# A change to a kernel

A Trainium2 kernel in raw Bass. Each change is traced through the code before it is run; then its result is given, and at the end why.

## The inputs

From the reference program:

~~~python
kernel_name = 'mk_cond_seq_d2_seqx_r8_9f6b7b'
~~~

The reference program's inputs, by name, type and shape:

~~~text
x: float32 [128, 32, 128]
cond_1024: float32 [128, 128]
L0_cond_Wqkv: float32 [128, 384]
L0_cond_bqkv: float32 [384]
L0_cond_Wproj: float32 [128, 128]
L0_cond_bproj: float32 [128]
L0_cond_W1: float32 [128, 512]
L0_cond_b1: float32 [512]
L0_cond_W2: float32 [512, 128]
L0_cond_b2: float32 [128]
L0_cond_Wt: float32 [128, 768]
L0_cond_bt: float32 [768]
L0_cond_g1: float32 [128]
L0_cond_be1: float32 [128]
L0_cond_g2: float32 [128]
L0_cond_be2: float32 [128]
L1_cond_norm1_w: float32 [128]
L1_cond_film1_w: float32 [128, 256]
L1_cond_film1_b: float32 [256]
L1_cond_q_w: float32 [128, 128]
L1_cond_q_b: float32 [128]
L1_cond_k_w: float32 [128, 128]
L1_cond_k_b: float32 [128]
L1_cond_v_w: float32 [128, 128]
L1_cond_v_b: float32 [128]
L1_cond_proj_w: float32 [128, 128]
L1_cond_proj_b: float32 [128]
L1_cond_norm2_w: float32 [128]
L1_cond_film2_w: float32 [128, 256]
L1_cond_film2_b: float32 [256]
L1_cond_mlp_w1: float32 [128, 512]
L1_cond_mlp_b1: float32 [512]
L1_cond_mlp_w2: float32 [512, 128]
L1_cond_mlp_b2: float32 [128]
~~~

## The kernel

This version passes the check below. Parts that the changes do not touch are left out, as marked.

~~~python
from contextlib import ExitStack
import concourse.bass as bass
from concourse import mybir
F32 = mybir.dt.float32
ALU = mybir.AluOpType
ACT = mybir.ActivationFunctionType
AX_X = mybir.AxisListType.X
P = 128
D = 128
NB = 128
L = 32
H, HD = 16, 8
FF = 512
NC = FF // P
TB = P // L
NT = NB * L // P
TG = 4
NG = NT // TG
GB = TG * TB
GN = TG * P
HQ = 4
VW = HD + 1
OW = H * VW
# ... lines 24 to 28 left out
W_AT, W_ALL = {}, 0
# ... lines 30 to 32 left out
C_NAMES = [("bt", 6), ("g1", 1), ("be1", 1), ("g2", 1), ("be2", 1), ("bq", 1), ("bk", 1), ("bv", 1), ("b1_0", NC),
           ("n1", 1), ("n2", 1), ("f1b", 2), ("f2b", 2), ("q1b", 1), ("k1b", 1), ("v1b", 1), ("b1_1", NC)]
C_AT, C_ALL = {}, 0
# ... lines 36 to 39 left out
def build(nc, x, cond, weights, columns, rows, out):
    with ExitStack() as ctx:
# ... lines 42 to 47 left out
        X = sb("X", [P, NT, D])
# ... lines 49 to 59 left out
        ident, mask, minus_half = (
            sb("ident", [P, P]), sb("mask", [P, P]), sb("minus_half", [P, TG]))
        kind = sb("kind", [P, 3, 4 * NG])
        stats, mv = sb("stats", [P, TG, 6]), sb("mv", [P, TG, 2])
        v_sb, mk, rstd, shift = (sb(n, [P, 2, TG]) for n in ("v_sb", "mk", "rstd", "shift"))
        sqm = sb("sqm", [P, TG])
        xhat = sb("xhat", [P, 2, GN])
        hA, h = sb("hA", [P, 2, GN]), sb("h", [P, 2, GN])
        Qs = sb("Qs", [P, 2, GN])
        Vs = sb("Vs", [P, 2, TG * OW])
# ... lines 70 to 75 left out
        PT = sb("PT", [P, TG, GN])
        rden, On, OTs = sb("rden", [P, 2, 2 * H]), sb("On", [P, 2, GN]), sb("OTs", [P, 2, GN])
        xg, yG, gb = sb("xg", [P, 2, GN]), sb("yG", [P, GN]), sb("gb", [P, GN])
        max1, nmax1 = sb("max1", [P, TG]), sb("nmax1", [P, 2, TG])
        den1, rden1 = sb("den1", [P, 2, TG]), sb("rden1", [P, TG])
        gT = Qx[:, :, :, :, :].rearrange("p v (n b) a t -> p v n (b a t)", n=NC)
        bank = [ctx.enter_context(nc.psum_tensor(f"bank{i}", [P, 512], F32)) for i in range(8)]
        hT_ps, y_ps = bank[0], bank[1]
        x_in = [sem(f"x_in{i}") for i in range(5)]
        cond_in, col_in, row_in, wt_in, wrest_in, wmlp_in = (sem(n) for n in ("cond_in", "col_in", "row_in", "wt_in", "wrest_in", "wmlp_in"))
# ... lines 86 to 92 left out
        stats_done, mv_done, v_ready, rstd_ready = sem("stats_done"), sem("mv_done"), sem("v_ready"), sem("rstd_ready")
        pool_chain, dve_chain = sem("pool_chain"), sem("dve_chain")
        xhat_ready, hT_ready, hA_ready, h_ready = (
            sem(n) for n in ("xhat_ready", "hT_ready", "hA_ready", "h_ready"))
# ... lines 97 to 102 left out
        s_copied = sem("s_copied")
        s_ready, smax_ready, st_ready, pt_ready, pv_done = (
            sem(n) for n in ("s_ready", "smax_ready", "st_ready", "pt_ready", "pv_done"))
        s_used = [sem(f"s_used{i}") for i in range(2)]
# ... lines 107 to 110 left out
        u_ready, g_ready = sem("u_ready"), sem("g_ready")
        out_done = sem("out_done")
        def w(name, i=0, n=D):
            at = W_AT[name][0] + i * n
            return W[:, at:at + n]
        def c(name, i=0):
            at = C_AT[name][0] + i
            return col[:, at:at + 1]
        def r(name):
            return row[:, R_NAMES.index(name), :]
        def by_tile(ap):
            return ap.rearrange("p (t d) -> p t d", t=TG)
        def by_seq(ap):
            return ap.rearrange("p (b t) -> p b t", t=L)
        def wait(eng, s, n):
            if not isinstance(n, int) or n > 0:
                eng.wait_ge(s, n)
        def group_steps(eng, step, first=1, turns=3):
            for g in range(first):
                step(g, g % 2)
            with eng.Fori(0, turns) as i:
                step(i * 2 + first, first % 2)
                step(i * 2 + first + 1, (first + 1) % 2)
            for g in range(first + 2 * turns, NG):
                step(g, g % 2)
        def known(g, low, high):
            return not isinstance(g, int) or low <= g < high
        def x_group(gg):
            if isinstance(gg, int):
                g = gg % NG
                return slice(g * TG, (g + 1) * TG)
            return bass.ds(((gg) % NG) * TG, TG)
        def x_tile(gg, t):
            if isinstance(gg, int):
                return slice((gg % NG) * TG + t, (gg % NG) * TG + t + 1)
            return bass.ds((gg % NG) * TG + t, 1)
        def seqs(gg):
            if isinstance(gg, int):
                return slice(gg * GB, (gg + 1) * GB)
            return bass.ds(gg * GB, GB)
        def one(gg):
            return slice(gg, gg + 1) if isinstance(gg, int) else bass.ds(gg, 1)
        block = ctx.enter_context(nc.Block())
        @block.sync
        def _(sp):
# ... lines 156 to 158 left out
            sp.dma_start(X[:, 0:TG, :], xv[:, 0:TG, :]).then_inc(x_in[0], 16)
            lo, hi = W_AT["Wt"][0], W_AT["Wproj"][0]
            sp.dma_start(W[:, lo:hi], weights[:, lo:hi]).then_inc(wt_in, 16)
            for g in range(1, 4):
                sp.dma_start(X[:, TG * g:TG * (g + 1), :], xv[:, TG * g:TG * (g + 1), :]).then_inc(x_in[g], 16)
            sp.dma_start(X[:, 4 * TG:, :], xv[:, 4 * TG:, :]).then_inc(x_in[4], 16)
            def spread_q(g, p):
                wait(sp, s_ready, 4 * g - 4)
# ... lines 167 to 169 left out
            def spread_v(g, p, k):
                sp.wait_ge(qkv_moved, 2 * g + 2)
                wait(sp, pv_done, 4 * g - 4)
                sp.dma_start(values_d[p].rearrange("(t x) w -> x t w", x=P),
                             Vs[:, p, :].rearrange("p (t w) -> p t w", t=TG)).then_inc(v_stored[p], 16)
# ... lines 175 to 187 left out
            def spread_gates(n, i, tiles):
                for b in range(TB):
                    sp.dma_start(gate[L * b:L * (b + 1), tiles, D * i:D * (i + 1)],
                                 src[b:b + 1, tiles, D * i:D * (i + 1)].broadcast_to([L, tiles.stop - tiles.start, D])).then_inc(gates_in[n], 16)
# ... lines 192 to 204 left out
            for g in range(NG):
                sp.wait_ge(x_updated, 3 * NG + 2 + g)
                sp.dma_start(ov[:, x_group(g), :], X[:, x_group(g), :]).then_inc(out_done, 16)
            sp.wait_ge(out_done, 16 * NG)
        @block.gpsimd
        def _(pool):
# ... lines 211 to 215 left out
            def power(gg, p):
                pool.wait_ge(v_ready, gg + 1)
                wait(pool, xhat_ready, gg - 1)
                pool.tensor_tensor(rstd[:, p, :], v_sb[:, p, :], minus_half[:, :], ALU.pow).then_inc(pool_chain, 1)
                pool.wait_ge(pool_chain, gg + 2)
                pool.tensor_tensor(shift[:, p, :], mk[:, p, :], rstd[:, p, :], ALU.mult).then_inc(rstd_ready, 1)
            def add_shift(gg, p, phase=0, g=-1):
                pool.wait_ge(hA_ready, gg + 1)
                if phase == 0:
                    wait(pool, qkv_ready, 3 * (g + 1))
                elif phase == 2:
                    pool.wait_ge(qkv1_ready, 3 * (g + 1))
                else:
                    pool.wait_ge(u_ready, NC * ((phase // 2) * NG + g + 1))
                pool.tensor_tensor(by_seq(h[:, p, :]), by_seq(hA[:, p, :]),
                                   B[:, seqs(gg)].unsqueeze(2).broadcast_to([P, GB, L]), ALU.add).then_inc(h_ready, 1)
            def subtract_max(g, t):
                tile = 4 * g + t
                pool.wait_ge(smax_ready, tile + 1)
                pool.tensor_tensor(by_seq(Ss[:, 1, :]), by_seq(Sc[:, :]),
                                   smax[:, 1, :].unsqueeze(2).broadcast_to([P, TB * HQ, L]),
                                   ALU.subtract).then_inc(s_used[1], 1)
            def keep(phase, g, p):
                gg = phase * NG + g
                bias = r(["bproj0", "b2_0", "bproj1", "b2_1"][phase]).unsqueeze(1).broadcast_to([P, TG, D])
                wait(pool, x_updated, gg)
                if phase < 2:
                    wait(pool, xg_ready, gg)
                    pool.tensor_tensor(by_tile(gb[:, :]), gate[:, x_group(g), D * phase:D * (phase + 1)], bias,
                                       ALU.mult).then_inc(gb_ready, 1)
                    pool.wait_ge(gb_ready, gg + 1)
                    pool.tensor_tensor(by_tile(xg[:, p, :]), by_tile(gb[:, :]), X[:, x_group(g), :],
                                       ALU.add).then_inc(xg_ready, 1)
                else:
                    pool.tensor_tensor(by_tile(xg[:, p, :]), X[:, x_group(g), :], bias, ALU.add).then_inc(xg_ready, 1)
            def add_gated(phase, g, p):
                gg = phase * NG + g
                pool.wait_ge(y_used, gg + 2)
                at = x_group(g) if isinstance(g, int) else bass.ds((gg + NG) % NG * TG, TG)
                pool.tensor_tensor(X[:, at, :], by_tile(yG[:, :]), by_tile(xg[:, p, :]), ALU.add).then_inc(x_updated, 1)
# ... lines 256 to 259 left out
            pool.wait_ge(ab_ready, 1)
            add_shift(0, 0)
            pool.memset(Vx[:, 1, :, :, :], 0.0).then_inc(zeros_ready, 1)
            add_shift(1, 1)
            power(2, 0)
            pool.memset(yG[:, :], 0.0).then_inc(x_updated, 1)
            subtract_max(0, 1)
            def attention0(g, p):
                add_shift(g + 2, p, 0, g)
                if known(g, 1, NG):
                    if p == 1:
                        pool.wait_ge(gates_in[1], 16 * TB)
                    keep(0, g, p)
                subtract_max(g, 3)
                power(g + 3, 1 - p)
                first = isinstance(g, int) and g == 0
                if not first:
                    add_gated(0, g - 1, 1 - p)
                if known(g, 0, NG - 1):
                    subtract_max(g + 1, 1)
                if first:
                    for i in range(5):
                        pool.wait_ge(x_in[i], 16)
# ... lines 283 to 290 stand in the diff
                add_shift(2 * NG + g + 2, p, 2, g)
            def mlp(phase):
                def step(g, p):
                    gg = phase * NG + g
                    first = isinstance(g, int) and g == 0
                    if phase == 1 or known(g, 0, 6):
                        add_shift(gg + 2, p, phase, g)
                    if phase == 1 or known(g, 0, 5):
                        power(gg + 3, 1 - p)
                    if phase == 1 and first:
                        pool.wait_ge(gates_in[2], 16 * TB)
                        add_gated(0, 7, 1)
                    elif phase == 1:
                        add_gated(1, g - 1, 1 - p)
                    keep(phase, g, p)
                return step
            group_steps(pool, attention0)
            group_steps(pool, mlp(1))
            group_steps(pool, attention1)
            group_steps(pool, mlp(3), turns=2)
        @block.vector
        def _(dve):
            links = [0]
# ... lines 314 to 329 left out
            link(dve.tensor_reduce(r_sums[:, :], ident[:, :].rearrange("p (n d) -> p n d", d=HD), AX_X, ALU.add))
            link(dve.tensor_reduce(r_mask[:, :], r_sums[:, :].rearrange("p (a r) -> p r a", a=HQ), AX_X, ALU.add))
            def row_stats(gg, tiles=range(TG)):
                for t in tiles:
                    last = dve.bn_stats(stats[:, t, :], X[:, x_tile(gg, t), :])
                if tiles[-1] == TG - 1:
                    last.then_inc(stats_done, 1)
            def aggregate(gg, p):
                for t in range(TG):
                    last = dve.bn_aggr(mv[:, t, :], stats[:, t, :])
                last.then_inc(mv_done, 1)
                dve.wait_ge(mv_done, gg + 1)
                wait(dve, rstd_ready, gg - 1)
                dve.scalar_tensor_tensor(out=sqm[:, :], in0=mv[:, :, 0], scalar=kind[:, 0, one(gg)], in1=mv[:, :, 0],
                                         op0=ALU.mult, op1=ALU.mult).then_inc(dve_chain, 1)
                dve.tensor_scalar(mk[:, p, :], mv[:, :, 0], kind[:, 1, one(gg)], None, ALU.mult)
                dve.wait_ge(dve_chain, gg + 1)
                dve.scalar_tensor_tensor(out=v_sb[:, p, :], in0=sqm[:, :], scalar=kind[:, 2, one(gg)], in1=mv[:, :, 1],
                                         op0=ALU.add, op1=ALU.add).then_inc(v_ready, 1)
            def modulate(gg, p, stats_of=None):
                if stats_of is not None:
                    dve.wait_ge(stats_done, stats_of + 1)
                dve.wait_ge(hT_ready, gg + 1)
# ... lines 353 to 359 stand in the diff
                    dve.reciprocal(rden1[:, :], den1[:, p, :]).then_inc(rden1_ready, 1)
                    dve.wait_ge(rden1_ready, g + 1)
                dve.wait_ge(y_ready, gg + 1)
                if phase < 2:
                    dve.wait_ge(x_updated, gg + 1)
                    dve.tensor_tensor(by_tile(yG[:, :]), by_tile(y_ps[:, :]), gate[:, x_group(g), D * phase:D * (phase + 1)],
                                      ALU.mult).then_inc(y_used, 1)
                elif phase == 2:
                    dve.wait_ge(xg_ready, gg + 1)
                    for t in range(TG):
                        last = dve.scalar_tensor_tensor(
                            out=X[:, x_tile(g, t), :], in0=y_ps[:, P * t:P * (t + 1)], scalar=rden1[:, t:t + 1],
                            in1=xg[:, p, P * t:P * (t + 1)], op0=ALU.mult, op1=ALU.add)
# ... lines 373 to 379 stand in the diff
                    dve.wait_ge(s_ready, 4 * g + t + 1)
                    S = bank[4]
                else:
                    dve.wait_ge(s_copied, 2 * g + t // 2 + 1)
                    S = Sc
                dve.tensor_reduce(smax[:, t % 2, :], by_seq(S[:, :]), AX_X, ALU.max).then_inc(smax_ready, 1)
            def subtract_max(g, t):
                dve.wait_ge(smax_ready, 4 * g + t + 1)
                dve.tensor_tensor(by_seq(Ss[:, 0, :]), by_seq(bank[4][:, :]),
                                  smax[:, 0, :].unsqueeze(2).broadcast_to([P, TB * HQ, L]),
                                  ALU.subtract).then_inc(s_used[0], 1)
            def turn(g, t):
                dve.wait_ge(s_used[t % 2], 2 * g + t // 2 + 1)
                wait(dve, pt_ready, 4 * g + t - 1)
                dve.transpose(St[:, t % 2, :], Ss[:, t % 2, :]).then_inc(st_ready, 1)
            def o_bank(half):
                return bank[6 + half][:, 0:2 * OW].rearrange("p (n w) -> p n w", w=VW)
            def invert_sums(g, half):
                dve.wait_ge(pv_done, 4 * g + 2 * half + 2)
                dve.reciprocal(rden[:, half, :].unsqueeze(2), o_bank(half)[:, :, HD:VW]).then_inc(rden_ready, 1)
            def normalise(g, p, half):
                dve.wait_ge(rden_ready, 2 * g + half + 1)
                if half == 0:
                    wait(dve, ot_ready, g - 1)
# ... lines 404 to 415 stand in the diff
                dve.wait_ge(x_in[gg], 16)
                row_stats(gg)
                dve.wait_ge(stats_done, gg + 1)
                aggregate(gg, gg % 2)
            dve.wait_ge(condT_ready, 1)
            dve.tensor_copy(cT[:, :], bank[1][:, 0:NB]).then_inc(ct_ready, 1)
            first_stats(0)
            dve.wait_ge(exp_c, 1)
            link(dve.tensor_scalar(sT[:, :], eT[:, :], 1.0, None, ALU.add))
            link(dve.reciprocal(eT[:, :], sT[:, :]))
            dve.tensor_tensor(sT[:, :], cT[:, :], eT[:, :], ALU.mult).then_inc(y_used, 1)
            dve.wait_ge(col_in, 16)
            for n, (name, i) in enumerate((("bt", 1), ("bt", 4), ("f1b", 0), ("f2b", 0))):
                dve.tensor_scalar(one_plus[:, n:n + 1], c(name, i), 1.0, None, ALU.add)
            link(dve.tensor_scalar(q_bias[:, :], c("bq"), SCALE0, None, ALU.mult))
            dve.wait_ge(x_in[1], 16)
            row_stats(1)
            def film0(phase, g_, be, sh):
                dve.wait_ge(film_ready, phase + 1)
                at = slice(phase * NB, (phase + 1) * NB)
                scale_ps = bank[6][:, (2 * phase + 1) * NB:(2 * phase + 2) * NB]
                shift_ps = bank[6][:, 2 * phase * NB:(2 * phase + 1) * NB]
                link(dve.tensor_scalar(t_mul[:, :], scale_ps, one_plus[:, phase:phase + 1], c(be), ALU.add, ALU.mult))
                dve.tensor_scalar(A[:, at], scale_ps, one_plus[:, phase:phase + 1], c(g_), ALU.add, ALU.mult)
                dve.scalar_tensor_tensor(out=B[:, at], in0=shift_ps, scalar=c("bt", sh), in1=t_mul[:, :],
                                         op0=ALU.add, op1=ALU.add).then_inc(ab_ready, 1)
            film0(0, "g1", "be1", 0)
            dve.tensor_scalar(k_bias[:, :], r_mask[:, :], c("bk"), None, ALU.mult).then_inc(bias_ready, 1)
            dve.wait_ge(ab_ready, 1)
            modulate(0, 0)
            dve.wait_ge(stats_done, 2)
            aggregate(1, 1)
# ... lines 448 to 452 left out
            dve.tensor_copy(bcol[:, 0, :], c("bv").broadcast_to([D, D]))
            dve.tensor_copy(bcol[:, 1, :], c("v1b").broadcast_to([D, D]))
# ... lines 455 to 459 left out
            for phase, (n_, f) in ((2, ("n1", "f1b")), (3, ("n2", "f2b"))):
                at = slice(phase * NB, (phase + 1) * NB)
                scale_ps = bank[7][:, (2 * phase - 4) * NB:(2 * phase - 3) * NB]
                shift_ps = bank[7][:, (2 * phase - 3) * NB:(2 * phase - 2) * NB]
                dve.tensor_scalar(A[:, at], scale_ps, one_plus[:, phase:phase + 1], c(n_), ALU.add, ALU.mult)
                last = dve.tensor_scalar(B[:, at], shift_ps, c(f, 1), None, ALU.add)
# ... lines 466 to 476 left out
            def attention0(g, p):
                first = isinstance(g, int) and g == 0
                modulate(g + 2, p)
                if not first:
# ... lines 481 to 483 left out
                if not first:
                    normalise(g - 1, 1 - p, 1)
                subtract_max(g, 2)
                row_stats(g + 3, (0, 1))
                turn(g, 2)
                row_stats(g + 3, (2, 3))
                dve.wait_ge(stats_done, g + 4)
                row_max(g, 3)
                aggregate(g + 3, 1 - p)
                invert_sums(g, 0)
                turn(g, 3)
                if known(g, 0, NG - 1):
                    row_max(g + 1, 0)
                normalise(g, p, 0)
                if known(g, 0, NG - 1):
                    subtract_max(g + 1, 0)
                if not first:
                    if p == 1:
                        dve.wait_ge(gates_in[1], 16 * TB)
                    update(0, g - 1, 1 - p)
                if known(g, 0, NG - 1):
                    turn(g + 1, 0)
                    row_max(g + 1, 1)
                if first:
                    dve.wait_ge(gates_in[0], 16 * TB)
            def mlp(phase):
                def step(g, p):
                    gg = phase * NG + g
                    if isinstance(g, int) and g == 0:
                        if phase == 1:
                            dve.wait_ge(gates_in[2], 16 * TB)
                            invert_sums(7, 1)
                            normalise(7, 1, 1)
                        else:
                            softmax1(7, 1)
                            update(2, 6, 0)
                    if phase < 3 or not isinstance(g, int) or g < 5:
                        row_stats(gg + 3)
                        modulate(gg + 2, p, gg + 3)
                        aggregate(gg + 3, 1 - p)
                    elif g < 6:
                        modulate(gg + 2, p)
                    if isinstance(g, int) and g == 0:
                        update(phase - 1, 7, 1)
                    else:
                        update(phase, g - 1, 1 - p)
# ... lines 530 to 549 stand in the diff
            lo, hi = W_AT["Wproj"][0], W_AT["W1_0"][0]
            act.dma_start(W[:, lo:hi], weights[:, lo:hi]).then_inc(wrest_in, 16)
            act.wait_ge(consts_ready, 1)
            act.activation(warm[:, :], minus_half[:, 0:1], ACT.Exp)
            act.wait_ge(ct_ready, 1)
            act.activation(eT[:, :], cT[:, :], ACT.Exp, scale=-1.0).then_inc(exp_c, 1)
# ... lines 556 to 562 stand in the diff
                last.then_inc(xhat_ready, 1)
            def move_q(g, p, k):
                act.wait_ge(qkv_ready, 3 * g + 1)
                wait(act, q_spread[p], 16 * HQ * k)
                act.activation(Qs[:, p, :], bank[2][:, :], ACT.Identity, bias=q_bias[:, :], scale=SCALE0).then_inc(qkv_moved, 1)
            def move_k(g, p, copies=range(HQ)):
                act.wait_ge(qkv_ready, 3 * g + 2)
                wait(act, s_ready, 4 * g - 4)
                for q in copies:
                    last = act.activation(Kx[:, p, q, :], bank[3][:, :], ACT.Identity, bias=k_bias[:, q:q + 1],
                                          scale=r_mask[:, q:q + 1])
                    last.then_inc(kx_ready, 1)
            def move_v(g, p, k):
                act.wait_ge(qkv_ready, 3 * g + 3)
                wait(act, v_stored[p], 16 * k)
                vs = Vs[:, p, :].rearrange("p (n w) -> p n w", w=VW)
                act.activation(vs[:, :, 0:HD], bank[2][:, :].rearrange("p (n d) -> p n d", d=HD),
                               ACT.Copy).then_inc(qkv_moved, 1)
            def exps(g, t):
                tile = 4 * g + t
                act.wait_ge(st_ready, tile + 1)
                wait(act, pv_done, tile - 3)
                act.activation(PT[:, t, :], St[:, t % 2, :], ACT.Exp).then_inc(pt_ready, 1)
            def copy_scores(g, t):
                act.wait_ge(s_ready, 4 * g + t + 1)
                wait(act, s_used[1], 2 * g + t // 2)
                act.activation(Sc[:, :], bank[5][:, :], ACT.Copy).then_inc(s_copied, 1)
            def move_o(g, p):
                act.wait_ge(ot_ready, g + 1)
                act.activation(OTs[:, p, :], bank[1][:, :], ACT.Copy).then_inc(ot_moved, 1)
            def gelus(m, p):
                for n in range(NC):
                    act.wait_ge(u_ready, NC * m + n + 1)
                    bias = c("b1_0" if m_layer[0] == 0 else "b1_1", n)
                    act.activation(gT[:, p, n, :], bank[2 + n][:, :], ACT.Gelu, bias=bias).then_inc(g_ready, 1)
            m_layer = [0]
            apply(0, 0)
            apply(1, 1)
            act.wait_ge(bias_ready, 1)
            act.dma_start(W[:, hi:], weights[:, hi:]).then_inc(wmlp_in, 16)
# ... lines 603 to 605 left out
            apply(2, 0)
# ... lines 607 to 609 left out
            def attention0(g, p, k):
                first = isinstance(g, int) and g == 0
                if known(g, 0, NG - 1):
                    move_k(g + 1, 1 - p, (0, 1))
                exps(g, 1)
                if known(g, 0, NG - 1):
                    move_k(g + 1, 1 - p, (2, 3))
                copy_scores(g, 3)
                exps(g, 2)
                if known(g, 0, NG - 1):
                    move_v(g + 1, 1 - p, k if p == 0 else k + 1)
                if not first:
                    move_o(g - 1, 1 - p)
                exps(g, 3)
                apply(g + 3, 1 - p)
                if known(g, 0, NG - 1):
                    copy_scores(g + 1, 1)
                    exps(g + 1, 0)
                if known(g, 0, NG - 2):
                    move_q(g + 2, p, k + 1)
            attention0(0, 0, 0)
            with act.Fori(0, 2) as i:
                attention0(i * 2 + 1, 1, i)
                attention0(i * 2 + 2, 0, i + 1)
            for g in range(5, NG):
                attention0(g, g % 2, g // 2)
            def mlp(phase):
# ... lines 637 to 650 stand in the diff
            def exps1(g, p):
                act.wait_ge(sm1_ready, g + 1)
                act.wait_ge(x_updated, 2 * NG + g)
                for t in range(TG):
                    last = act.activation(St[:, p, P * t:P * (t + 1)], Ss[:, p, P * t:P * (t + 1)], ACT.Exp,
                                          scale=SCALE1, bias=nmax1[:, p, t:t + 1], accum_out=den1[:, p, t:t + 1])
                last.then_inc(p1_ready, 1)
            def move_p1(g, p):
                act.wait_ge(p1T_ready, g + 1)
                act.activation(PT[:, p, :], bank[6][:, :], ACT.Copy).then_inc(p1T_moved, 1)
            def move_qkv1(g, p, which):
                act.wait_ge(qkv1_ready, 3 * g + which + 1)
                if which == 0:
                    act.activation(Qs[:, p, :], bank[2][:, :], ACT.Identity, bias=c("q1b")).then_inc(qkv1_moved, 1)
                elif which == 1:
                    act.activation(Kx[:, p, 0, :], bank[3][:, :], ACT.Identity, bias=c("k1b")).then_inc(qkv1_moved, 1)
                else:
                    act.activation(Vs[:, p, 0:GN], bank[4][:, :], ACT.Copy).then_inc(qkv1_moved, 1)
            def attention1(g, p):
                first = isinstance(g, int) and g == 0
                if not first:
                    exps1(g - 1, 1 - p)
                move_qkv1(g, p, 0)
                move_qkv1(g, p, 1)
# ... lines 675 to 681 stand in the diff
        @block.tensor
        def _(pe):
            pe.wait_ge(consts_ready, 1)
            pe.wait_ge(cond_in, 16)
            pe.transpose(bank[1][:, 0:NB], c_tok[:, :], ident[:, :]).then_inc(condT_ready, 1)
            def rows_T(gg, p):
                pe.wait_ge(xhat_ready, gg + 1)
                wait(pe, hA_ready, gg)
                for t in range(TG):
                    last = pe.transpose(hT_ps[:, P * t:P * (t + 1)], xhat[:, p, P * t:P * (t + 1)], ident[:, :])
                last.then_inc(hT_ready, 1)
            pe.wait_ge(y_used, 1)
            pe.wait_ge(wt_in, 16)
            for n, i in enumerate((0, 1)):
                last = pe.matmul(bank[6][:, n * NB:(n + 1) * NB], w("Wt", i), sT[:, :], start=True, stop=True)
            last.then_inc(film_ready, 1)
            rows_T(0, 0)
            pe.wait_ge(ab_ready, 1)
            for n, i in enumerate((3, 4)):
                pe.matmul(bank[6][:, (n + 2) * NB:(n + 3) * NB], w("Wt", i), sT[:, :], start=True, stop=True)
            for n, i in enumerate((2, 5)):
                last = pe.matmul(bank[4][:, n * D:(n + 1) * D], sT[:, :], w("Wt", i), start=True, stop=True)
# ... lines 704 to 709 stand in the diff
                pe.matmul(bank[2][:, :], w("Wqkv", 0), h[:, p, :], start=True, stop=True).then_inc(qkv_ready, 1)
            def keys0(g, p):
                wait(pe, kx_ready, HQ * g)
                pe.matmul(bank[3][:, :], w("Wqkv", 1), h[:, p, :], start=True, stop=True).then_inc(qkv_ready, 1)
            def values0(g, p):
                pe.wait_ge(qkv_moved, 2 * g + 1)
                for t in range(TG):
                    last = pe.matmul(bank[2][:, P * t:P * (t + 1)], h[:, p, P * t:P * (t + 1)], w("Wqkv", 2),
                                     start=True, stop=True)
                last.then_inc(qkv_ready, 1)
            def scores0(g, p, t):
                tile = 4 * g + t
                if t % 2 == 0:
                    wait(pe, s_used[0], 2 * g + t // 2)
                else:
                    wait(pe, s_copied, 2 * g + t // 2)
                for b in range(TB):
                    at = P * t + L * b
                    last = pe.matmul(bank[4 + t % 2][:, P * b:P * (b + 1)], Qx[:, p, TB * t + b, :, :].rearrange("p a t -> p (a t)"), Kx[:, p, :, at:at + L],
                                     start=True, stop=True)
                last.then_inc(s_ready, 1)
            def weigh0(g, p, t):
                tile = 4 * g + t
                pe.wait_ge(pt_ready, tile + 1)
                if t % 2 == 0:
                    wait(pe, o_used, 2 * g - 1 + t // 2)
                for q in range(HQ):
                    for b in range(TB):
                        at = (t % 2) * OW + q * HQ * VW
                        last = pe.matmul(bank[6 + t // 2][L * b:L * (b + 1), at:at + HQ * VW],
# ... lines 740 to 742 left out
            def output_T(g, p):
                pe.wait_ge(o_used, 2 * g + 2)
                pe.wait_ge(y_used, g + 1)
                for t in range(TG):
                    last = pe.transpose(bank[1][:, P * t:P * (t + 1)], On[:, p, P * t:P * (t + 1)], ident[:, :])
                last.then_inc(ot_ready, 1)
            def project0(g, p):
                pe.wait_ge(ot_moved, g + 1)
                for t in range(TG):
                    last = pe.matmul(y_ps[:, P * t:P * (t + 1)], OTs[:, p, P * t:P * (t + 1)], w("Wproj"),
# ... lines 753 to 764 left out
            pe.matmul(bank[5][:, 2 * D:3 * D], bcol[:, 0, :], w("Wproj"), start=True, stop=True)
            pe.matmul(bank[5][:, 3 * D:4 * D], bcol[:, 1, :], w("proj1"), start=True, stop=True).then_inc(fold_ready, 1)
            pe.wait_ge(q_spread[0], 16 * HQ)
            pe.wait_ge(kx_ready, HQ)
            scores0(0, 0, 0)
            queries0(1, 1)
            pe.wait_ge(rows_ready, 1)
            scores0(0, 0, 1)
            def attention0(g, p, k):
                first = isinstance(g, int) and g == 0
                rows_T(g + 2, p)
                scores0(g, p, 2)
                if known(g, 0, NG - 1):
                    keys0(g + 1, 1 - p)
                pe.wait_ge(v_spread[p], 16 * HQ * (k + 1))
                weigh0(g, p, 0)
                scores0(g, p, 3)
                if known(g, 0, NG - 1):
                    values0(g + 1, 1 - p)
                if not first:
                    output_T(g - 1, 1 - p)
                weigh0(g, p, 1)
                if known(g, 0, NG - 1):
# ... lines 788 to 793 stand in the diff
                    scores0(g + 1, 1 - p, 1)
                if known(g, 0, NG - 2):
                    queries0(g + 2, p)
                weigh0(g, p, 2)
                weigh0(g, p, 3)
            attention0(0, 0, 0)
            with pe.Fori(0, 2) as i:
                attention0(i * 2 + 1, 1, i)
# ... lines 802 to 824 stand in the diff
                pe.wait_ge(h_ready, 2 * NG + g + 1)
                wait(pe, qkv1_moved, 3 * g)
                pe.matmul(bank[2][:, :], w("q1"), h[:, p, :], start=True, stop=True).then_inc(qkv1_ready, 1)
                pe.matmul(bank[3][:, :], w("k1"), h[:, p, :], start=True, stop=True).then_inc(qkv1_ready, 1)
                for t in range(TG):
                    last = pe.matmul(bank[4][:, P * t:P * (t + 1)], h[:, p, P * t:P * (t + 1)], wvp[:, :],
                                     start=True, stop=True)
                last.then_inc(qkv1_ready, 1)
            def scores1(g, p):
                pe.wait_ge(qkv1_moved, 3 * g + 2)
                wait(pe, s1_masked, g)
                for t in range(TG):
                    at = slice(P * t, P * (t + 1))
                    last = pe.matmul(bank[7][:, at], Qs[:, p, at], Kx[:, p, 0, at], start=True, stop=True)
                last.then_inc(s1_ready, 1)
            def probs_T(g, p):
                pe.wait_ge(p1_ready, g + 1)
                for t in range(TG):
                    last = pe.transpose(bank[6][:, P * t:P * (t + 1)], St[:, p, P * t:P * (t + 1)], ident[:, :])
                last.then_inc(p1T_ready, 1)
            def values1(g, p):
                pe.wait_ge(p1T_moved, g + 1)
                pe.wait_ge(x_updated, 2 * NG + g + 1)
                for t in range(TG):
                    at = slice(P * t, P * (t + 1))
                    last = pe.matmul(y_ps[:, at], PT[:, p, at], Vs[:, p, at], start=True, stop=True)
                last.then_inc(y_ready, 1)
            def mlp(phase):
                def step(g, p):
                    gg = phase * NG + g
# ... lines 855 to 865 stand in the diff
                        down(phase, g - 1, 1 - p)
                    elif phase == 1:
                        project0(7, 1)
                    else:
# ... lines 870 to 891 stand in the diff
           L1_cond_v_w, L1_cond_v_b, L1_cond_proj_w, L1_cond_proj_b, L1_cond_norm2_w, L1_cond_film2_w,
           L1_cond_film2_b, L1_cond_mlp_w1, L1_cond_mlp_b1, L1_cond_mlp_w2, L1_cond_mlp_b2):
    import numpy as np
    import concourse.bacc as bacc
    from concourse.bass_utils import run_bass_kernel_spmd
    def by_a(m):
        return m.reshape(m.shape[:-1] + (HQ, HQ, HD)).swapaxes(-3, -2).reshape(m.shape)
    def chunks(m):
        return m.reshape(-1, P, m.shape[-1]).swapaxes(0, 1).reshape(P, -1)
    wqkv = np.asarray(L0_cond_Wqkv).reshape(D, 3, D)
    bqkv = np.asarray(L0_cond_bqkv).reshape(3, D)
    bt = np.asarray(L0_cond_bt).reshape(6, D)
    ws = {"Wt": L0_cond_Wt, "film1": L1_cond_film1_w, "film2": L1_cond_film2_w, "Wproj": L0_cond_Wproj,
          "v1": L1_cond_v_w, "proj1": L1_cond_proj_w, "Wqkv": by_a(wqkv).reshape(D, 3 * D), "W1_0": L0_cond_W1,
          "W2_0": chunks(np.asarray(L0_cond_W2)), "q1": L1_cond_q_w, "k1": L1_cond_k_w, "W1_1": L1_cond_mlp_w1,
          "W2_1": chunks(np.asarray(L1_cond_mlp_w2))}
    cs = {"bt": bt, "g1": L0_cond_g1, "be1": L0_cond_be1, "g2": L0_cond_g2, "be2": L0_cond_be2, "bq": by_a(bqkv[0]),
          "bk": by_a(bqkv[1]), "bv": bqkv[2], "b1_0": L0_cond_b1, "n1": L1_cond_norm1_w, "n2": L1_cond_norm2_w,
          "f1b": L1_cond_film1_b, "f2b": L1_cond_film2_b, "q1b": L1_cond_q_b, "k1b": L1_cond_k_b, "v1b": L1_cond_v_b,
          "b1_1": L1_cond_mlp_b1}
    rs = {"gate0": bt[2], "gate1": bt[5], "bproj0": L0_cond_bproj, "b2_0": L0_cond_b2, "bproj1": L1_cond_proj_b,
          "b2_1": L1_cond_mlp_b2}
# ... lines 914 to 926 left out
~~~

## The check

Each version is built for the chip and then run in the instruction-level simulator with its race detector on. The run must end, and the outputs must be finite and agree with the reference within bounds. A version can fail by a data race, a semaphore race, a deadlock, NaN or inf, wrong values, a read of memory that it has not written, or a refusal by the build. The simulator fills memory that was never written with NaN and refuses most reads of bytes that still belong to an earlier tile. The race detector takes semaphore waits and drains, with what follows from them, as order. Queue order serves between TensorE's matmuls and transposes, except in the row-tile case below; on another engine it does not order a compute instruction's write after an earlier compute instruction's read, whatever the distance. It also counts as data races, when nothing orders them, two engines on one PSUM bank and 32-partition quadrant, reads included; two matmuls from different row tiles of one tiling mode into one bank and quadrant; and two Pool instructions in which different Q7 cores both read or both write the same 16 partitions, the cores being counted from each operand's start partition. A wait on an engine's compute instruction covers its earlier compute instructions. Most reads of SBUF or PSUM bytes last written under another tensor's name are refused, padding included.

## Change 1, to the kernel above

~~~diff
--- before.py
+++ after.py
@@ -283,8 +283,18 @@
                     pool.wait_ge(gates_in[0], 16 * TB)
                     pool.wait_ge(rows_ready, 1)
                     keep(0, g, p)
+            def scale_rows(gg, p):
+                pool.wait_ge(rstd_ready, gg + 1)
+                if isinstance(gg, int) and gg == 2 * NG + 3:
+                    pool.wait_ge(hT_ready, gg)
+                else:
+                    pool.wait_ge(hT_ready, gg - 1)
+                at = x_group(gg % NG) if isinstance(gg, int) else bass.ds(gg % NG * TG, TG)
+                pool.tensor_tensor(by_tile(xhat[:, p, :]), X[:, at, :],
+                                   rstd[:, p, :].unsqueeze(2).broadcast_to([P, TG, D]), ALU.mult).then_inc(xhat_ready, 1)
             def attention1(g, p):
                 power(2 * NG + g + 3, 1 - p)
+                scale_rows(2 * NG + g + 3, 1 - p)
                 if isinstance(g, int) and g == 0:
                     add_gated(1, 7, 1)
                 keep(2, g, p)
@@ -353,7 +363,7 @@
                 wait(dve, h_ready, gg - 1)
                 dve.tensor_tensor(by_seq(hA[:, p, :]), by_seq(hT_ps[:, :]),
                                   A[:, seqs(gg)].unsqueeze(2).broadcast_to([P, GB, L]), ALU.mult).then_inc(hA_ready, 1)
-            def update(phase, g, p):
+            def update(phase, g, p, y=y_ps):
                 gg = phase * NG + g
                 if phase == 2:
                     dve.wait_ge(p1_ready, g + 1)
@@ -373,7 +383,7 @@
                     last.then_inc(x_updated, 1)
                 else:
                     dve.wait_ge(xg_ready, gg + 1)
-                    dve.tensor_tensor(X[:, x_group(g), :], by_tile(y_ps[:, :]), by_tile(xg[:, p, :]),
+                    dve.tensor_tensor(X[:, x_group(g), :], by_tile(y[:, :]), by_tile(xg[:, p, :]),
                                       ALU.add).then_inc(x_updated, 1)
             def row_max(g, t):
                 if t % 2 == 0:
@@ -404,12 +414,17 @@
                 dve.tensor_tensor(On[:, p, 2 * P * half:2 * P * (half + 1)].rearrange("p (n d) -> p n d", d=HD),
                                   o_bank(half)[:, :, 0:HD], rden[:, half, :].unsqueeze(2).broadcast_to([P, 2 * H, HD]),
                                   ALU.mult).then_inc(o_used, 1)
-            def softmax1(g, p):
+            def softmax1(g, p, stats_of=None):
                 dve.wait_ge(s1_ready, g + 1)
                 dve.tensor_tensor(by_tile(Ss[:, p, :]), by_tile(bank[7][:, :]),
                                   mask[:, :].unsqueeze(1).broadcast_to([P, TG, P]), ALU.add).then_inc(s1_masked, 1)
+                if stats_of is not None:
+                    row_stats(stats_of, (0, 1))
                 dve.wait_ge(s1_masked, g + 1)
                 dve.tensor_reduce(max1[:, :], by_tile(Ss[:, p, :]), AX_X, ALU.max).then_inc(max1_ready, 1)
+                if stats_of is not None:
+                    row_stats(stats_of, (2, 3))
+                    dve.wait_ge(stats_done, stats_of + 1)
                 dve.wait_ge(max1_ready, g + 1)
                 dve.tensor_scalar(nmax1[:, p, :], max1[:, :], -SCALE1, None, ALU.mult).then_inc(sm1_ready, 1)
             def first_stats(gg):
@@ -530,20 +545,21 @@
                 return step
             def attention1(g, p):
                 if known(g, 1, NG):
-                    softmax1(g - 1, 1 - p)
-                row_stats(2 * NG + g + 3)
-                dve.wait_ge(stats_done, 2 * NG + g + 4)
+                    softmax1(g - 1, 1 - p, 2 * NG + g + 3)
+                else:
+                    row_stats(2 * NG + g + 3)
+                    dve.wait_ge(stats_done, 2 * NG + g + 4)
+                aggregate(2 * NG + g + 3, 1 - p)
                 if isinstance(g, int) and g == 0:
                     update(1, 7, 1)
                 if known(g, 2, NG):
                     update(2, g - 2, p)
-                aggregate(2 * NG + g + 3, 1 - p)
                 modulate(2 * NG + g + 2, p)
             group_steps(dve, attention0)
             group_steps(dve, mlp(1))
             group_steps(dve, attention1, first=2)
             group_steps(dve, mlp(3), turns=2)
-            update(3, 7, 1)
+            update(3, 7, 1, bank[7])
         @block.scalar
         def _(act):
             act.dma_start(col[:, :], columns).then_inc(col_in, 16)
@@ -556,7 +572,10 @@
             act.dma_start(row[:, :, :], rows.unsqueeze(0).broadcast_to([P, len(R_NAMES), D])).then_inc(row_in, 16)
             def apply(gg, p):
                 act.wait_ge(rstd_ready, gg + 1)
-                wait(act, hT_ready, gg - 1)
+                if isinstance(gg, int) and gg == 3 * NG + 3:
+                    act.wait_ge(hT_ready, gg)
+                else:
+                    wait(act, hT_ready, gg - 1)
                 for t in range(TG):
                     last = act.activation(xhat[:, p, P * t:P * (t + 1)], X[:, x_tile(gg, t), :], ACT.Identity,
                                           bias=shift[:, p, t:t + 1], scale=rstd[:, p, t:t + 1])
@@ -637,14 +656,13 @@
                 def step(g, p):
                     m_layer[0] = phase // 2
                     m = (phase // 2) * NG + g
-                    if isinstance(g, int) and g == 0 and phase == 3:
+                    first = isinstance(g, int) and g == 0
+                    if first and phase == 3:
                         exps1(7, 1)
+                        move_p1(7, 1)
                     gelus(m, p)
-                    if isinstance(g, int) and g == 0:
-                        if phase == 1:
-                            move_o(7, 1)
-                        else:
-                            move_p1(7, 1)
+                    if first and phase == 1:
+                        move_o(7, 1)
                     if phase < 3 or not isinstance(g, int) or g < 5:
                         apply(phase * NG + g + 3, 1 - p)
                 return step
@@ -675,7 +693,6 @@
                 move_qkv1(g, p, 2)
                 if not first:
                     move_p1(g - 1, 1 - p)
-                apply(2 * NG + g + 3, 1 - p)
             group_steps(act, mlp(1))
             group_steps(act, attention1, first=2)
             group_steps(act, mlp(3), turns=2)
@@ -704,6 +721,13 @@
             last.then_inc(film_ready, 1)
             pe.wait_ge(wrest_in, 16)
             pe.transpose(bank[5][:, 0:D], w("v1"), ident[:, :]).then_inc(fold_ready, 1)
+            def up(phase, g, p, chunks=range(NC)):
+                m = (phase // 2) * NG + g
+                pe.wait_ge(h_ready, phase * NG + g + 1)
+                for n in chunks:
+                    wait(pe, g_ready, NC * (m - 1) + n + 1)
+                    last = pe.matmul(bank[2 + n][:, :], w(f"W1_{phase // 2}", n), h[:, p, :], start=True, stop=True)
+                    last.then_inc(u_ready, 1)
             def queries0(g, p):
                 pe.wait_ge(h_ready, g + 1)
                 wait(pe, qkv_moved, 2 * g)
@@ -788,6 +812,11 @@
                     pe.wait_ge(q_spread[1 - p], 16 * HQ * ((k if p == 0 else k + 1) + 1))
                     pe.wait_ge(kx_ready, HQ * (g + 2))
                     scores0(g + 1, 1 - p, 0)
+                if not known(g, 0, NG - 1):
+                    pe.wait_ge(s_copied, 2 * NG)
+                    pe.wait_ge(s_used[0], 2 * NG)
+                    pe.wait_ge(wmlp_in, 16)
+                    up(1, 0, 0)
                 if not first:
                     project0(g - 1, 1 - p)
                 if known(g, 0, NG - 1):
@@ -802,23 +831,16 @@
                 attention0(i * 2 + 2, 0, i + 1)
             for g in range(5, NG):
                 attention0(g, g % 2, g // 2)
-            def up(phase, g, p):
-                m = (phase // 2) * NG + g
-                pe.wait_ge(h_ready, phase * NG + g + 1)
-                for n in range(NC):
-                    wait(pe, g_ready, NC * (m - 1) + n + 1)
-                    last = pe.matmul(bank[2 + n][:, :], w(f"W1_{phase // 2}", n), h[:, p, :], start=True, stop=True)
-                    last.then_inc(u_ready, 1)
-            def down(phase, g, p):
+            def down(phase, g, p, y=y_ps):
                 gg, m = phase * NG + g, (phase // 2) * NG + g
                 pe.wait_ge(g_ready, NC * (m + 1))
                 if phase == 1:
                     pe.wait_ge(y_used, gg + 1)
-                else:
+                elif y is y_ps:
                     pe.wait_ge(x_updated, gg + 1)
                 for t in range(TG):
                     for n in range(NC):
-                        last = pe.matmul(y_ps[:, P * t:P * (t + 1)], gT[:, p, n, P * t:P * (t + 1)],
+                        last = pe.matmul(y[:, P * t:P * (t + 1)], gT[:, p, n, P * t:P * (t + 1)],
                                          w(f"W2_{phase // 2}", n), start=(n == 0), stop=(n == NC - 1))
                 last.then_inc(y_ready, 1)
             def qkv1(g, p):
@@ -855,11 +877,14 @@
                     first = isinstance(g, int) and g == 0
                     if first and phase == 3:
                         values1(6, 0)
-                    up(phase, g, p)
                     if first and phase == 1:
                         output_T(7, 1)
-                    if first and phase == 3:
+                    elif first:
+                        up(phase, g, p, (0, 1, 2))
                         probs_T(7, 1)
+                        up(phase, g, p, (3,))
+                    else:
+                        up(phase, g, p)
                     if phase < 3 or not isinstance(g, int) or g < 6:
                         rows_T(gg + 2, p)
                     if not first:
@@ -870,22 +895,22 @@
                         values1(7, 1)
                 return step
             def attention1(g, p):
-                if isinstance(g, int) and g == 0:
-                    down(1, 7, 1)
+                first = isinstance(g, int) and g == 0
+                if first:
+                    pe.wait_ge(g_ready, NC * NG)
                 if known(g, 2, NG):
                     values1(g - 2, p)
                 qkv1(g, p)
+                if first:
+                    down(1, 7, 1)
                 rows_T(2 * NG + g + 2, p)
                 if known(g, 1, NG):
                     probs_T(g - 1, 1 - p)
                 scores1(g, p)
-            pe.wait_ge(s_copied, 2 * NG)
-            pe.wait_ge(s_used[0], 2 * NG)
-            pe.wait_ge(wmlp_in, 16)
             group_steps(pe, mlp(1))
             group_steps(pe, attention1, first=2)
             group_steps(pe, mlp(3), turns=2)
-            down(3, 7, 1)
+            down(3, 7, 1, bank[7])
 def kernel(x, cond_1024, L0_cond_Wqkv, L0_cond_bqkv, L0_cond_Wproj, L0_cond_bproj, L0_cond_W1, L0_cond_b1,
            L0_cond_W2, L0_cond_b2, L0_cond_Wt, L0_cond_bt, L0_cond_g1, L0_cond_be1, L0_cond_g2, L0_cond_be2,
            L1_cond_norm1_w, L1_cond_film1_w, L1_cond_film1_b, L1_cond_q_w, L1_cond_q_b, L1_cond_k_w, L1_cond_k_b,
~~~

### Trace

1. The hunks, in order.
   - Pool gains `scale_rows` for gg 19..26. It reads `X` and `rstd`, writes `xhat`, waits `rstd_ready` and `hT_ready`, and increments `xhat_ready`.
   - `update` gains `y`.
   - `softmax1` interleaves `row_stats` (`stats`, `stats_done`).
   - DVE `attention1` moves `aggregate` ahead of the updates. The last `update` reads `bank[7]`.
   - ACT `apply` has a stricter wait at gg 27.
   - ACT `mlp(3)` calls `move_p1(7, 1)` before the gelus. ACT `attention1` loses `apply`.
   - PE `up` gains `chunks` and moves earlier. `up(1, 0, 0)` is issued in `attention0(7)` with the three waits that stood before `mlp(1)`.
   - `down` gains `y`. `mlp(3)` step 0 splits `up` around `probs_T(7, 1)`. `attention1(0)` runs `qkv1(0)` before `down(1, 7, 1)`. The last `down` writes `bank[7]`.

2. Do two engines now increment `xhat_ready` without order? ACT makes counts 1..19 (apply 0..18; the last is in mlp(1) step 7, 8+7+3=18). Pool makes 20..27 and ACT resumes at 28. `scale_rows(19)` is reached with integer g = 0, and 2·8+3 = 19 takes `pool.wait_ge(hT_ready, gg)`. hT_ready 19 means `rows_T(18)`, which itself waited xhat_ready 19, so ACT's 19th is ordered before Pool's first. On return, gg 27 takes `act.wait_ge(hT_ready, gg)`; `rows_T(26)` waited 27. Both handovers are ordered.

3. Is `scale_rows` safe on its buffers?
   - First trip, gg 19, slot 1: the earlier reader of xhat[1] is rows_T(17), inside hT 19.
   - gg 20, slot 0: waits hT 19, so rows_T(18) is done.
   - Middle trip, g = 4, gg 23, slot 1: waits hT 22, so rows_T(21) is done.
   - Last, gg 26, slot 0: hT 25, so rows_T(24) is done. The integer branch gives 26 % 8 = 2, rows 8..11.
   - rstd is written by `power` on the same engine; rstd_ready gg+1 is waited. `power(21)` overwrites rstd[1] only after xhat_ready 20, which is scale_rows(19) itself.
   - Every Pool operand starts at partition 0 in SBUF, so the cores do not cross and the engine is legal for it.

4. Are X's values ready for it? rstd follows `row_stats` of the same rows. For gg 23, X group 7 comes from Pool's `add_gated(1, 7, 1)`. DVE step 2's update(2, 0) waits y_ready, and `values1(0)` waited x_updated 17 = 1 + 16 updates, so the step 4 stats follow it. For gg 24 at step 5, update(2, 2) at step 4 followed values1(2) with x_updated 19, so updates through gg 17 are done, group 0's gg 16 among them. The earlier `row_stats` in softmax1 is therefore ordered on DVE without relying on queue order.

5. Is the dropped shift a change of value? `shift` = mean·kind[1]·rstd. The lines filling `kind` are left out. Layer 1 has `norm1_w` and `norm2_w` with no norm bias, its B takes no be term, and `kind` holds per-group factors for mean² and for the mean; this fits an RMS norm with zero shift in phases 2 and 3. gg 19..26 all lie there. Nothing printed contradicts it.

6. DVE hazards of the moved lines. `stats` is rewritten after the previous aggregate's mv_done wait. `mv` and `sqm` are rewritten after `stats_done` and `mv_done` waits, which cover the earlier v_sb read. `max1` is rewritten after s1_masked. Inside attention1, rden1's next write follows the next step's stats_done wait. stats_done increments once per group: tiles (2, 3) contain the last tile. `aggregate(19)` waits rstd_ready 18, long met. These close.

7. Does the new Pool wait make a cycle? At step 0, scale_rows(19) holds `add_gated(1, 7, 1)` until rows_T(18). PE reaches that after qkv1(0) (h_ready 17, Pool mlp(1) step 6) and down(1, 7) (y_used 16, update(1, 6)); rows_T(18) needs hA 18, from modulate(17) in mlp(1). None needs the held add. At step g, rows_T(2NG+g+2) needs scale_rows from Pool step g−1, which needs rows_T of PE step g−2. There is no cycle. apply(27) needs rows_T(26), which PE issues after up(3, 0) and before anything that needs apply(27).

8. Early `up(1, 0, 0)`: at an unrolled g = 7 only, since known() is True for loop values. It writes banks 2..5 and its g_ready count is negative for m = 0, so no wait there.
   - Bank 2's last reader is move_v(7); PE has waited v_spread[1] at 16·4·4 = 256, which follows that move through the DMA.
   - Bank 3: kx_ready 32 was waited in step 6.
   - Bank 4: s_used[0] 16, the last DVE subtract, row_max before it.
   - Bank 5: s_copied 16.
   - h_ready 9 is add_shift(8), Pool step 6.
   - The delayed project0(6) and weigh0(7, 2..3) are not needed by copy_scores(7, 3) or subtract_max(7, 2), so those waits end.
   - Gelus then write gT[0] in Qx; u_ready covers every scores0 read.

9. qkv1(0) before down(1, 7): banks 2..4 need gelus(7) done, and `pe.wait_ge(g_ready, NC * NG)` = 32 says so. down reads gT, which move_qkv1 (Qs, Kx, Vs) does not touch. y_ready order stays 16 before 17.

10. mlp(3) step 0: values1(6) waits p1T_moved 7, which on ACT follows move_qkv1(7, 2), so up's banks 2..4 are free; bank 5 was read last by the gelus. ACT now blocks on p1T_ready 8 before the gelus. PE's three chunks need old g_ready values (29..31) and probs_T needs p1_ready 8, which exps1(7) gives earlier. No loop. PT[1] was last read by values1(5), before probs_T(7) on PE.

11. Final bank: down(3, 7) writes bank 7 without an x_updated wait. Its last reader is softmax1(7), ordered through p1_ready 8 into probs_T(7). update(3, 6) reads bank 1 meanwhile, a different bank. update(3, 7) waits y_ready 32; the output waits x_updated 33. The Trainium skill's PSUM page makes collisions a matter of one bank and quadrant, so these two do not meet.

12. The riskiest new access is Pool's write of xhat with its shared `xhat_ready`, closed by `pool.wait_ge(hT_ready, gg)` at 19 and the matching ACT wait at 27. No fault was found; the residual doubt is the unseen `kind` rows and the left-out lines. The forecast is a pass.

Verdict before the run: it passes the check (chance of passing: 86 in 100).

### Result

The version passed the check.

## Why change 1 passed

A near version failed with a semaphore race:

~~~text
SemaphoreRace: Pool (I-597) increments semaphore 134:xhat_ready from 19 to 20 and is not ordered after PE (I-4013)'s wait for it >= 19, which can be met by Activation (I-2738) (incremented it to 19) and also by this update: on hardware the wait may pass after either.
~~~

From that version to this one:

~~~diff
--- before.py
+++ after.py
@@ -286,5 +286,8 @@
             def scale_rows(gg, p):
                 pool.wait_ge(rstd_ready, gg + 1)
-                pool.wait_ge(hT_ready, gg - 1)
+                if isinstance(gg, int) and gg == 2 * NG + 3:
+                    pool.wait_ge(hT_ready, gg)
+                else:
+                    pool.wait_ge(hT_ready, gg - 1)
                 at = x_group(gg % NG) if isinstance(gg, int) else bass.ds(gg % NG * TG, TG)
                 pool.tensor_tensor(by_tile(xhat[:, p, :]), X[:, at, :],
@@ -570,5 +573,8 @@
             def apply(gg, p):
                 act.wait_ge(rstd_ready, gg + 1)
-                wait(act, hT_ready, gg - 1)
+                if isinstance(gg, int) and gg == 3 * NG + 3:
+                    act.wait_ge(hT_ready, gg)
+                else:
+                    wait(act, hT_ready, gg - 1)
                 for t in range(TG):
                     last = act.activation(xhat[:, p, P * t:P * (t + 1)], X[:, x_tile(gg, t), :], ACT.Identity,
~~~

The riskiest point is the change of producer on `xhat_ready`. ACT makes increments 1 to 19 (`apply` 0 to 18), Pool makes 20 to 27 (`scale_rows` 19 to 26), and ACT resumes at 28.

`rows_T(18)` waits for 19. The near version let Pool go on at `pool.wait_ge(hT_ready, gg - 1)`, which is 18 and proves only that `rows_T(17)` is done. So Pool's increment "from 19 to 20" was not ordered after PE's wait for >= 19, which either Activation's or Pool's update could meet. That is the message. Nor was it ordered after Activation's increment to 19, which would also have made it safe.

This version uses `pool.wait_ge(hT_ready, gg)` at gg 19. The count 19 comes from `rows_T(18)`, which has already passed its wait, so only ACT's increment can have met it.

The edited `act.wait_ge(hT_ready, gg)` does the same at gg 27, where `rows_T(26)` waits for count 27, Pool's last. The message does not show that side; that it fails alone is not run. Within one producer's stretch the weaker `gg - 1` wait still frees the `xhat` slot, whose last reader is `rows_T(gg - 2)`.

On a chip. No chip run of this version is shown, and a pass in the simulator leaves that open.

The trace in hindsight. The forecast was right. Step 2 decided it, finding both handovers and the counts 19, 20 and 28 that the near version's message bears out at the first. Step 8 is false in one detail: "its g_ready count is negative for m = 0"; the counts are -3, -2, -1 and 0, and `wait` skips all four because it needs n > 0. Step 7's line for step g holds only from g = 2: at g = 1, `scale_rows(19)` needs `rows_T(18)`, which is PE step 0, and there is still no cycle. Step 5 rested on the left-out lines that fill `kind`, and step 8 on left-out lines behind `v_spread`. The pass settles the dropped shift within the check's bounds, and the early `up(1, 0, 0)` and bank 7 accesses in the simulator.

To carry over. When a change hands a counting semaphore from one engine to another, check that the new producer's first increment is ordered after the consumer's wait for the old producer's last count, or after the old producer's increments that this wait counts. A wait that only frees the buffer slot can be one count too weak.
